# A change to a kernel

A Trainium2 kernel in raw Bass. Each change is traced through the code before it is run; then its result is given, and at the end why.

## The inputs

From the reference program:

~~~python
kernel_name = 'mk_gnn_preln_d4_gnn_r16_55f4eb'
~~~

The reference program's inputs, by name, type and shape:

~~~text
x: float32 [6250, 128]
src: int32 [200000]
dst: int32 [200000]
L0_gnn_W: float32 [128, 128]
L0_gnn_b: float32 [128]
L1_gnn_W: float32 [128, 128]
L1_gnn_b: float32 [128]
L2_gnn_W_in: float32 [128, 128]
L2_gnn_b_in: float32 [128]
L2_gnn_W_out: float32 [128, 128]
L2_gnn_b_out: float32 [128]
L2_gnn_w_ih: float32 [384, 256]
L2_gnn_w_hh: float32 [384, 128]
L2_gnn_b_ih: float32 [384]
L2_gnn_b_hh: float32 [384]
L3_gnn_W1: float32 [128, 128]
L3_gnn_a1_src: float32 [4, 32]
L3_gnn_a1_dst: float32 [4, 32]
L3_gnn_b1: float32 [128]
L3_gnn_g1: float32 [128]
L3_gnn_beta1: float32 [128]
L3_gnn_W2: float32 [128, 128]
L3_gnn_a2_src: float32 [4, 32]
L3_gnn_a2_dst: float32 [4, 32]
L3_gnn_b2: float32 [128]
L3_gnn_g2: float32 [128]
L3_gnn_beta2: float32 [128]
~~~

## The kernel

This version passes the check below. Parts that the changes do not touch are left out, as marked.

~~~python
import concourse.bass as bass
from concourse import mybir
from contextlib import ExitStack
def gnn_kernel(nc, a, out):
    f32, bf16, f32r = mybir.dt.float32, mybir.dt.bfloat16, mybir.dt.float32r
    i32, u32, i16, u16 = mybir.dt.int32, mybir.dt.uint32, mybir.dt.int16, mybir.dt.uint16
    ALU, ACT, AX = mybir.AluOpType, mybir.ActivationFunctionType, mybir.AxisListType
    ds = bass.ds
    P = 128
    N, D = a["x"].shape
    E = a["src"].shape[0]
    NB = -(-N // P)
    NP = NB * P
    TAIL = N - (NB - 1) * P
    H, FH = a["L3_gnn_a1_src"].shape
    EPS = 1e-5
    SLOPE = 0.2
    SPLIT = 3
    HALF = 2
    RW = D + 2 * H
    SW = D + H
# ... lines 22 to 26 left out
    PER_BANK = 3
# ... lines 28 to 30 left out
    assert RT % 2 == 0
    NCH = RT // 2
    CK = 2 * P
    MID = OT // 2
    STAIR = OT + 24
    GR = -(-NCH // 2)
    PB = 7
    NPB = NB // PB
    assert PB * NPB == NB
    SLOTS = GR * NPB
    SHARE = 10
    LW = 2 * P
    KEYS = OVR * P
    SORT = 1 << 18
    SC = SORT // P
    EP = 125
    EC = E // EP
    assert EP * EC == E
    BT = 32
    BATCHES = -(-E // (P * BT))
# ... lines 51 to 56 stand in the diff
    NCB = NB // CB
    NO_ROW = TILES * P
    def dram(name, shape, dt):
        return nc.dram_tensor(name, shape, dt, kind="Internal").ap()
    key_d = dram("keys", [KEYS], i32)
    src_d = dram("sources", [KEYS], i32)
    list_d = dram("edge_rows", [OVR + 1, LW], f32)
    count_d = dram("counts", [NCH, P, NB * CK], bf16)
    x2_d = dram("node_parts", [NP, HALF * D], f32)
    reset_d = dram("segment_resets", [OVR, P], f32)
    plane_d = dram("score_planes", [4 * OT, P, 2, P], f32)
    place_d = dram("segment_places", [P, OVR], bf16)
    other_d = dram("gather_rows", [P, TILES], u32)
    group_d = dram("group_resets", [H, OVR + 2], f32)
    xs_d = dram("x_spill", [P, NB * D], f32)
    scr_d = [dram(f"sort_scratch{t}", [SORT], f32) for t in range(2)]
    table_d = [dram(f"table{k}", [NP, RW], f32) for k in range(2)]
    bias_d = dram("segment_terms", [OVR * P + NP, H], f32)
    rows_d = dram("degree_rows", [2, 2, NP], f32)
    sums_d = dram("segment_sums", [TILES * P + 1, RW], f32)
    ctx = ExitStack()
    with ctx:
# ... lines 79 to 84 left out
        arena = sb("arena", [P, 40064], f32)
# ... lines 86 to 88 left out
        def AR(lo, n):
            return arena[:, lo:lo + n]
# ... lines 91 to 94 left out
        AT = AR(25088, 6400)
        O3 = AR(36864, OT * 192).bitcast(bf16).rearrange("p (q t f) -> p q t f", t=SPLIT, f=D)
# ... lines 97 to 136 left out
        source = list_rows[:, :, 0:P]
# ... lines 138 to 147 left out
        PARTS = ((0, 24), (24, NB))
        HALVED = (((0, 12), (12, 24)), ((24, 36), (36, NB)))
        CO = [c for c in range(NCH) if c > MID] + [c for c in range(MID + 1)]
        GW = 4
        GROUPS = -(-NB // GW)
        inv_wide = [AR(1024 * t, 1024).rearrange("p (k n) -> p k n", k=2) for t in range(2)]
        has_wide = rounded("has_wide", [P, 2, 512], 34688)
        degree_rows = AR(39360, 2 * P)[0:2 * NB]
        aT = [AR(2048 + 1024 * t, 1024).rearrange("p (k n) -> p k n", k=2) for t in range(2)]
        rz = [AR(4096 + 1024 * t, 1024).rearrange("p (k n) -> p k n", k=2) for t in range(2)]
        normed_rows = AT[:, 0:NP].rearrange("p (b f) -> p b f", f=D)
        norm_work = AR(35712, CB * D).rearrange("p (b f) -> p b f", f=D)
        hT0 = [AR(36608 + 384 * t, 384) for t in range(3)]
        hT, nn, gt, new = ([AR(6144 + 1024 * v + 512 * t, 512) for t in range(2)] for v in range(4))
        TAB = AR(13056, NB * RW).rearrange("p (b f) -> p b f", f=RW)
        ring = [AR(4352 * t, 4352).rearrange("p (g r) -> p g r", r=RW) for t in range(RING)]
        onehot = AR(19720, BT * P).rearrange("p (g d) -> p g d", d=P)
        out_rows = AR(23816, 4352).rearrange("p (g r) -> p g r", r=RW)
        PA = 31
# ... lines 167 to 172 stand in the diff
        PARTED = [slice(b, min(b + 7, hi)) for lo, hi in ((0, PA), (PA, NB)) for b in range(lo, hi, 7)]
        def parted(blk):
            home = blk.start >= PA
            return parts3[home][:, blk.start - PA * home:blk.stop - PA * home, :, :]
        raw, seg_max, weight = (AR(32520 + P * t, P) for t in range(3))
        lined = AR(32904, P)
        chunk_terms = AR(34320, H * P)
        chunk_resets = AR(34832, P)
        chunk_planes = AR(34960, H * P).rearrange("p (h e) -> p h e", h=H)
        plane_in = [AR(35848 + 260 * t, 260) for t in range(2)]
        first_al = AR(40000, OT * H).rearrange("p (q h) -> p q h", h=H)
        hT3 = [AR(6664 + 384 * t, 384) for t in range(3)]
        first_term = AR(19720, OT * RW).rearrange("p (q f) -> p q f", f=RW)
        own = AR(0, NB * RW).rearrange("p (b f) -> p b f", f=RW)
        far_part = AR(8432, OT * (RW + 1)).rearrange("p (q f) -> p q f", f=RW + 1)
        group_max = AR(28168, OVR)[0:H]
        ACC = AR(20216, NB * (RW + 1)).rearrange("p (b f) -> p b f", f=RW + 1)
        far_hot = AR(26932, LOW * P).rearrange("p (s n) -> p s n", n=P)
        UA = AR(26932, NP).rearrange("p (b f) -> p b f", f=D)
# ... lines 192 to 275 left out
        source_in = [vec[:, 2 * t:2 * t + 2, :].bitcast(bf16) for t in range(2)]
        block_at = shift[:, :].bitcast(bf16).rearrange("p (t e) -> p t e", t=2)
        third_source = hot_at
# ... lines 279 to 281 left out
        PS = ctx.enter_context(nc.psum_tensor("PS", [P, 8, 512], f32))
# ... lines 283 to 285 left out
        for name in ["edges_loaded", "vec_loaded", "x_loaded", "const_ready",
# ... lines 287 to 297 left out
                     "table_ready", "table_stored", "bias_set", "first_rows", "chunk_in", "chunk_done", "plane_stored", "scores_lined", "rows_in_0", "rows_in_1",
# ... lines 299 to 301 left out
                     "pick_hot", "pick_used", "rows_picked", "far_clear", "far_in0", "far_in1", "far_turned", "group_done", "far_back",
# ... lines 303 to 308 left out
        def need(eng, name, value):
            if not (isinstance(value, int) and value <= 0):
                eng.wait_ge(s[name], value)
# ... lines 312 to 354 left out
        GPB = -(-BT // PER_BANK)
# ... lines 356 to 358 left out
        PIECES = ((0, 12), (12, 24), (24, BT))
# ... lines 360 to 365 left out
        HALVES = (range(0, 4), range(4, NCB))
        def blocks_of(i):
            return slice(CB * HALVES[i][0], CB * HALVES[i][-1] + CB)
        def chunk_of(g):
            return min(PER_BANK * g + PER_BANK - 1, NB - 1) // CB
        def last_group(c):
            return (CB * c + CB - 1) // GW
        def projected(g):
            return [u for u in range(XG) if last_group(chunk_of(u)) + 3 == g]
        STORED = ((0, 8), (8, 11), (11, XG))
        PER_LAYER = 16 * len(STORED) + 16
        def stored(j):
            return PER_LAYER * j + 16 * len(STORED)
        def due(c, lag):
            def at(g):
                return min(chunk_of(min(g + (lag > 1), XG - 1)) + lag, NCB)
            return [g for g in range(XG) if at(g) == c]
        LOW_HOT = 12
        def low_sums(c):
# ... lines 385 to 401 stand in the diff
        @block.sync
        def _(sp):
            sp.dma_start(dst_i, a["dst"].rearrange("(p j) -> p j", p=EP)).then_inc(s["edges_loaded"], 16)
            sp.dma_start(next_key[0:EP - 1, :], a["dst"].rearrange("(p j) -> p j", p=EP)[1:EP, 0:2])\
              .then_inc(s["edges_loaded"], 16)
            sp.wait_ge(s["pad_ready"], 9)
            sp.dma_start(key_d[E:KEYS].rearrange("(p j) -> p j", p=112), pad_k).then_inc(s["pad_stored"], 16)
            sp.dma_start(src_d[E:KEYS].rearrange("(p j) -> p j", p=112), pad_s).then_inc(s["pad_stored"], 16)
            sp.dma_start(list_d[0:1, :], pad_row).then_inc(s["list_stored"], 16)
            sp.dma_start(X[:, 0:NB - 1, :], a["x"][0:(NB - 1) * P, :].rearrange("(b p) f -> p b f", p=P))\
              .then_inc(s["x_loaded"], 16)
            sp.dma_start(X[0:TAIL, NB - 1, :], a["x"][(NB - 1) * P:N, :]).then_inc(s["x_loaded"], 16)
            sp.wait_ge(s["listed"], 1)
            sp.wait_ge(s["pad_stored"], 32)
            sp.dma_start(kchunk, key_d.rearrange("(q p e) -> p q e", p=P, e=P)).then_inc(s["chunk_loaded"], 16)
            sp.dma_start(schunk, src_d.rearrange("(q p e) -> p q e", p=P, e=P)).then_inc(s["chunk_loaded"], 16)
            for n, name in enumerate(vec_names):
                sp.dma_start(vec[:, n, :], a[name].partition_broadcast(P)).then_inc(s["vec_loaded"], 16)
            for k, name in enumerate(col_names):
# ... lines 421 to 460 left out
            for k in range(3):
                for m in range(SLOTS):
# ... lines 463 to 469 left out
                    if k == 0 and 14 <= m < 14 + H:
                        for x in range(4):
                            sp.dma_start(plane_d.rearrange("(q x) (h t) c e -> x h t q c e", x=4, h=H)[x, m - 14, :, :, 0, :],
                                         same[BT * x:BT * x + BT, :, :]).then_inc(s["segs_stored"], 16)
# ... lines 474 to 512 left out
            def store_table(j, x):
                lo, hi = (min(PER_BANK * u, NB) for u in STORED[x])
                sp.wait_ge(s["table_ready"], XG * j + STORED[x][1])
                sp.dma_start(table_d[j][P * lo:P * hi, :].rearrange("(b p) f -> p b f", p=P), TAB[:, lo:hi, :])\
                  .then_inc(s["table_stored"], 16)
            for j in range(2):
# ... lines 519 to 522 left out
                    sp.dma_start(xs_d, X[:, :, :].rearrange("p b f -> p (b f)")).then_inc(s["x_moved"], 16)
                store_table(j, 2)
                if j == 0:
                    sp.wait_ge(s["segs_stored"], 16 * (4 + 4 * H))
                    sp.dma_start(places, place_d).then_inc(s["segs_loaded"], 16)
                    sp.dma_start(other, other_d).then_inc(s["segs_loaded"], 16)
                sp.wait_ge(s["bias_set"], 16 * NB * (j + 1))
                def load_chunk(q):
                    need(sp, "chunk_done", OT * j + q)
                    sp.dma_start(chunk_terms, bias_d[P * q * P:P * (q + 1) * P, :].rearrange("(t e) h -> t (e h)", e=P))\
                      .then_inc(s["chunk_in"], 16)
                    sp.dma_start(chunk_resets, reset_d[P * q:P * (q + 1), :]).then_inc(s["chunk_in"], 16)
                def store_chunk(q):
                    sp.wait_ge(s["chunk_done"], OT * j + q + 1)
                    for x in range(4):
                        sp.dma_start(plane_d[4 * q + x, :, 1, :].rearrange("(h t) e -> t h e", h=H),
                                     chunk_planes[BT * x:BT * x + BT, :, :]).then_inc(s["plane_stored"], 16)
                def terms(k):
                    n = BATCHES * j + k
                    need(sp, "logits", n - 1)
# ... lines 543 to 561 stand in the diff
                terms(0)
                terms(1)
                for k in range(BATCHES):
                    n = BATCHES * j + k
                    by_tile = sums_d[BT * k * P:BT * (k + 1) * P, :].rearrange("(t e) w -> e t w", e=P)
                    sp.wait_ge(s["tops_in"], n + 1)
                    if k == BATCHES - 1:
                        for lo, hi in PIECES[:-1]:
                            sp.wait_ge(s["sums_taken"], GPB * n + hi // PER_BANK)
                            sp.dma_start(by_tile[:, lo:hi, :], out_rows[:, lo:hi, :]).then_inc(s[f"sums_stored{n % 2}"], 16)
                    sp.wait_ge(s["sums_taken"], GPB * (n + 1))
                    sp.dma_start(far[BT * k % P:BT * k % P + BT, BT * k // P, :], out_rows[0:1, :, :])\
                      .then_inc(s[f"far_in{n % 2}"], 16)
                    lo = PIECES[-1][0] if k == BATCHES - 1 else 0
                    sp.dma_start(by_tile[:, lo:BT, :], out_rows[:, lo:BT, :]).then_inc(s[f"sums_stored{n % 2}"], 16)
                    if k % 4 == 0 and k // 4 + 1 < OT and k + 4 < BATCHES:
                        load_chunk(k // 4 + 1)
                    if k % 4 == 1 and k // 4 + 1 < OT and k + 3 < BATCHES:
                        store_chunk(k // 4 + 1)
                    if k + 2 < BATCHES:
                        terms(k + 2)
                    if k + 3 < BATCHES:
                        sources(k + 3)
                    if k == BATCHES - 2:
                        sp.dma_start(group_reset, group_d).then_inc(s["group_in"], 16)
                        sp.wait_ge(s["rows_picked"], picked_ahead(j, BATCHES))
                        sp.dma_start(TAB, table_d[j].rearrange("(b p) f -> p b f", p=P)).then_inc(s["table_stored"], 16)
            sp.wait_ge(s["rows_picked"], picked_ahead(1, BATCHES))
# ... lines 590 to 598 left out
        def _(pool):
# ... lines 600 to 605 left out
            g_.memset(pad_row[:, 0:P], float(NO_KEY)).then_inc(s["pad_ready"], 1)
            g_.memset(bias_fill, FAR).then_inc(s["pad_ready"], 1)
            g_.memset(no_sums[:, 0:SW], 0.0).then_inc(s["pad_ready"], 1)
            g_.memset(no_sums[:, SW:RW], FAR).then_inc(s["pad_ready"], 1)
# ... lines 610 to 756 left out
            for q in range(OT):
                g_.indirect_dma_start(out=O2[:, q, :, :].bitcast(f32).rearrange("p t f -> p (t f)"), out_offset=None, in_=x2_d[:, :],
                                      in_offset=bass.IndirectOffsetOnAxis(ap=first_idx[:, q:q + 1], axis=0))\
                  .then_inc(s["far_rows"], 16)
            pool.wait_ge(s["fills_stored"], 144)
            for j in range(2):
                for b in range(NB):
                    if b % PER_BANK == 0:
                        pool.wait_ge(s["table_ready"], XG * j + b // PER_BANK + 1)
                    g_.indirect_dma_start(out=bias_d[:, :],
                                          out_offset=bass.IndirectOffsetOnAxis(ap=bias_idx[:, b:b + 1], axis=0),
                                          in_=TAB[:, b, SW:RW], in_offset=None).then_inc(s["bias_set"], 16)
                pool.wait_ge(s["table_stored"], stored(j))
                for q in range(OT):
                    g_.indirect_dma_start(out=first_term[:, q, :], out_offset=None, in_=table_d[j][:, :],
                                          in_offset=bass.IndirectOffsetOnAxis(ap=first_idx[:, q:q + 1], axis=0))\
                      .then_inc(s["first_rows"], 16)
                if j == 0:
                    pool.wait_ge(s["segs_loaded"], 32)
                for k in range(BATCHES):
# ... lines 777 to 782 stand in the diff
                            pool.wait_ge(s["pick_used"], picked_ahead(j, k - 1) + PAUSES.index(i) + 1)
                        g_.indirect_dma_start(out=ring[n % RING][:, i, :], out_offset=None, in_=table_d[j][:, :],
                                              in_offset=bass.IndirectOffsetOnAxis(ap=other[:, t:t + 1], axis=0))\
                          .then_inc(s[f"rows_in_{n % RING}"], 16)
                for b in range(2):
                    pool.wait_ge(s[f"sums_stored{b}"], 16 * stores(j, b))
                    pool.wait_ge(s[f"far_in{b}"], 16 * done_batches(j, b))
                for b in range(NB):
                    g_.indirect_dma_start(out=own[:, b, :], out_offset=None, in_=sums_d[:, :],
                                          in_offset=bass.IndirectOffsetOnAxis(ap=sum_idx[:, OT + b:OT + b + 1], axis=0))\
                      .then_inc(s[f"own_in{int(b // CB in HALVES[1])}"], 16)
        @block.scalar
        def _(act):
            c_ = nc.scalar
            def turn_keys(j):
                act.wait_ge(s["tr_rows"], j + 1)
                if j >= 2:
                    act.wait_ge(s["cmp_ready"], 8 * (j - 1))
                c_.activation(keysT[j % 2].rearrange("p x r -> p (x r)"), PS[:, 6 + j % 2, 0:P].bitcast(bf16), ACT.Copy)\
                  .then_inc(s["keys_turned"], 1)
            turn_keys(0)
            for j in range(RT):
                for g in range(8):
# ... lines 806 to 809 left out
                    at = 16 * (m % 16)
                    c_.activation(AB[c % 2][:, :, at:at + 16].rearrange("p s (k r) -> p s k r", k=2),
# ... lines 812 to 967 left out
            for j in range(2):
                act.wait_ge(s["table_ready"], XG * (j + 1))
                act.wait_ge(s["x_moved"], 16)
                for blk in PARTED:
                    c_.activation(parted(blk)[:, :, 0, :], TAB[:, blk, 0:SW], ACT.Copy).then_inc(s["part_hi"], 1)
# ... lines 973 to 976 left out
                def take_sums(n):
# ... lines 978 to 980 left out
                    for g in range(0, BT, PER_BANK):
                        m = GPB * n + g // PER_BANK
                        width = min(PER_BANK, BT - g)
                        act.wait_ge(s["seg_sums"], m + 1)
                        c_.activation(out_rows[:, g:g + width, 0:SW],
                                      PS[:, 4 + m % 2, 0:width * SW].rearrange("p (t f) -> p t f", f=SW), ACT.Copy)\
                          .then_inc(s["sums_taken"], 1)
                for k in range(BATCHES):
# ... lines 989 to 991 left out
                    act.wait_ge(s[f"rows_in_{n % RING}"], 16 * rows_through(n))
                    need(act, "rows_picked", picked_ahead(j, k + 1))
                    need(act, "scores_turned", n)
                    c_.activation(lined.rearrange("p (h g) -> p g h", h=H), ring[n % RING][:, :, D:SW], ACT.Copy)\
# ... lines 996 to 1002 left out
                    c_.activation(ring[n % RING][:, :, D:SW], PS[:, 2, 0:H * BT].rearrange("p (h t) -> p t h", h=H), ACT.Copy)\
# ... lines 1004 to 1008 left out
                    c_.activation(out_rows[:, :, SW:RW], PS[:, 1, 0:H * BT].rearrange("p (h t) -> p t h", h=H), ACT.Copy)\
# ... lines 1010 to 1017 left out
                for i in range(2):
                    act.wait_ge(s["top_logit"], 2 * j + i + 1)
                    part = tops[:, :, blocks_of(i), :]
                    c_.activation(part, part, ACT.Exp).then_inc(s["top_weight"], 1)
# ... lines 1022 to 1038 left out
        def _(pe):
# ... lines 1040 to 1053 left out
            def turn(j, slot, ring):
                pe.wait_ge(s["picked"], j + 1)
                need(pe, "keys_turned", j - 1)
                at = PS[:, 6 + slot, 0:P].bitcast(bf16)
                t_.transpose(at[:, 0:P], kb[slot], ident16[:, :])
                t_.transpose(at[:, P:2 * P], grow[ring][:, P + 64:LW].bitcast(bf16), ident16[:, :]).then_inc(s["tr_rows"], 1)
# ... lines 1060 to 1094 left out
            def tables_behind(t):
# ... lines 1096 to 1100 left out
                if t == 3:
                    pe.wait_ge(s["turn_src"], 2)
                    pe.wait_ge(s["segs_ready"], 1)
                    for q in range(OT):
                        last = t_.transpose(PSf[:, 2048 + q * P:2048 + (q + 1) * P], source[:, q, :], ident[:, :])
# ... lines 1106 to 1147 left out
            def stair(k, t, tile):
                pe.wait_ge(s["stair_hot"], STAIR * k + t + 1)
                need(pe, "stair_added", STAIR * k + t - 3)
                for part in range(SPLIT):
                    last = t_.matmul(PS[:, 4 + t % 4, 0:CK], O3[:, ds(tile, 1), part, :].rearrange("p o f -> p (o f)"), hots[t % 4],
                                     start=(part == 0), stop=(part == SPLIT - 1))
# ... lines 1154 to 1162 left out
            def aggregate(k, own, weight=None):
                if k == 0:
                    pe.wait_ge(s["vec_loaded"], 16 * WEIGHTS)
                for m in range(SLOTS):
                    g, p = m // NPB, m % NPB
                    piece_rows(k, m, own)
                    if k == 0:
                        for t, at in ((2, 11), (3, 14), (4, 17), (5, 20)):
                            if m == at:
# ... lines 1172 to 1195 left out
            for m, (v, c, s_) in enumerate(LOADS):
# ... lines 1197 to 1205 left out
                for h in range(2):
# ... lines 1207 to 1210 left out
                    for b in range(lo, hi, 4):
# ... lines 1212 to 1215 left out
                        for t in range(HALF):
                            row = O2[:, j, t, :] if j < OT else X2[:, j - OT, t, :]
                            last = t_.matmul(PS[:, bank, 0:w * P].rearrange("p (s l) -> p s l", l=P), row,
# ... lines 1219 to 1229 left out
            def cell_gates(g):
# ... lines 1231 to 1235 left out
                for at, lo, alone in ((7, 2 * D, True), (4, 0, False), (5, D, False)):
                    t_.matmul(PS[:, at, 0:w], whh[:, lo:lo + D], h1, start=True, stop=alone)
                pe.wait_ge(s[f"cell_in{g % 2}"], 64 * (g // 2 + 1))
                for x, at in enumerate((4, 5, 6)):
                    t_.matmul(PS[:, at, 0:w], gate_bias[x], has_wide[:, g % 2, 0:w], start=(at == 6), stop=False)
                for k in range(2):
                    pe.wait_ge(s["gru_aT"], 2 * g + k + 1)
                    for at, lo in ((4, 0), (6, 2 * D), (5, D)):
                        last = t_.matmul(PS[:, at, 0:w], wih[:, k, lo:lo + D], aT[g % 2][:, k, 0:w], start=False,
# ... lines 1245 to 1311 left out
            def turn_scores(n):
                pe.wait_ge(s["scores_lined"], n + 1)
                need(pe, "scores_taken", n)
                t_.transpose(PS[:, 0, 0:P], lined, ident[:, :]).then_inc(s["scores_turned"], 1)
            def turn_weights(n):
                pe.wait_ge(s["weights"], n + 1)
                need(pe, "weighed", 4 * n)
                need(pe, "tops_in", n)
                t_.transpose(PS[:, 2, 0:P], weight, ident[:, :]).then_inc(s["weights_turned"], 1)
                t_.transpose(PS[:, 1, 0:P], seg_max, ident[:, :]).then_inc(s["tops_turned"], 1)
            def segment_sums(n):
                for g in range(BT):
                    m = GPB * n + g // PER_BANK
                    if g % PER_BANK == 0:
                        need(pe, "sums_taken", m - 1)
                    if g % 8 == 0:
                        pe.wait_ge(s["hot_ready"], 4 * n + g // 8 + 1)
                        pe.wait_ge(s["weighed"], 4 * n + g // 8 + 1)
                    last = t_.matmul(sums_bank(n, g), onehot[:, g, :], ring[n % RING][:, g, 0:SW], start=True, stop=True)
# ... lines 1331 to 1344 stand in the diff
                for b in range(2):
                    pe.wait_ge(s[f"far_in{b}"], 16 * done_batches(j, b))
                for q in range(OT):
                    last = t_.transpose(PSf[0:H, q * P:(q + 1) * P], far[:, q, SW:RW], ident[:, :])
                last.then_inc(s["far_turned"], 1)
                pe.wait_ge(s["group_done"], j + 1)
                for q in range(OT):
                    last = t_.transpose(PS[:, 4, q * H:(q + 1) * H], group_max[:, q * P:(q + 1) * P], ident[0:H, 0:H])
                last.then_inc(s["far_back"], 1)
                pe.wait_ge(s["far_ready"], j + 1)
                for t in range(LOW):
                    if t % 16 == 0:
                        pe.load(low_regs, low_qi[0:1, t:t + 16])
                        tiles = [pe.snap(r, min_val=0, max_val=OT - 1) for r in low_regs]
                    c = t // PER_BANK
                    if t % LOW_HOT == 0:
                        pe.wait_ge(s["low_hot"], -(-LOW // LOW_HOT) * j + t // LOW_HOT + 1)
                    if t < NB:
                        if t % PER_BANK == 0 and c >= 7:
                            pe.wait_ge(s[f"low_copied{(c - 7) % 2}"], low_copied(j, c - 7))
                        at = PS[:, c % 7, t % PER_BANK * (RW + 1):(t % PER_BANK + 1) * (RW + 1)]
                    else:
                        if t == NB:
                            for x in range(2):
                                pe.wait_ge(s[f"low_copied{x}"], low_copied(j, XG - 1 - (XG - 1 - x) % 2))
                        need(pe, "low_added", (OT - 1) * j + t - NB - 6 if t - NB >= 7 else (OT - 1) * j)
                        at = PS[:, (t - NB) % 7, 0:RW + 1]
                    last = t_.matmul(at, far_hot[:, t, :], far_part[:, ds(tiles[t % 16], 1), :].rearrange("p o f -> p (o f)"),
                                     start=True, stop=True)
                    if t >= NB - 1 or t % PER_BANK == PER_BANK - 1:
                        last.then_inc(s["low_sums"], 1)
            def column_sums(view, name, j):
                for c in range(NCB):
                    pe.wait_ge(s[name], NCB * j + c + 1)
                    lo, hi = CB * c, min(CB * c + CB, NB - 1)
                    for b in range(lo, hi, 4):
                        w = min(4, hi - b)
                        t_.matmul(PS[:, 7, 0:w * D], ones[:, :], view[:, b:b + w, :].rearrange("p b f -> p (b f)"),
                                  start=(b == 0), stop=False)
                t_.matmul(PS[:, 7, 0:D], ones[0:TAIL, :], view[0:TAIL, NB - 1, :], start=False, stop=True)\
                  .then_inc(s["bn_sum"], 1)
            pe.wait_ge(s["vec_loaded"], 16 * WEIGHTS)
# ... lines 1387 to 1392 stand in the diff
                        segment_sums(n - 1)
                    turn_scores(n)
                    if 0 < k < BATCHES - 1:
                        segment_sums(n - 1)
                    turn_weights(n)
                    if k + 1 < BATCHES:
                        pick_rows(j, k + 1)
                segment_sums(BATCHES * (j + 1) - 1)
                far_groups(j)
                column_sums(UA, "added", j)
                column_sums(UB, "bn_squared", j)
        @block.vector
        def _(dve):
            v_ = nc.vector
            chained = [0]
            def link(ins):
                chained[0] += 1
                ins.then_inc(s["dve_chain"], 1)
                dve.wait_ge(s["dve_chain"], chained[0])
# ... lines 1412 to 1451 left out
            link(v_.tensor_tensor(first_lo, iota_row[:, :].unsqueeze(1).broadcast_to([P, OT, P]),
                                  first_f[:, 1, :].unsqueeze(2).broadcast_to([P, OT, P]), ALU.is_equal))
            link(v_.tensor_tensor(first_blk, iota_row[:, 0:NB].unsqueeze(1).broadcast_to([P, OT, NB]),
                                  first_f[:, 0, :].unsqueeze(2).broadcast_to([P, OT, NB]), ALU.is_equal))
            dve.sem_inc(s["hist_src"])
            link(v_.tensor_copy(match[:, OT:RT], node_id[:, :]))
            link(v_.tensor_scalar(first_idx[:, :], first, float(NP - 1), None, ALU.min))
# ... lines 1459 to 1463 left out
            total, upto, before = (cnt[:, t, 0:NB] for t in (1, 2, 3))
            link(v_.tensor_copy(total, PS[:, 1, 0:NB]))
            link(v_.tensor_tensor_scan(upto, total, total, 0.0, ALU.add, ALU.max))
            link(v_.tensor_tensor(before, upto, total, ALU.subtract))
            link(v_.tensor_tensor(before, before, PS[:, 2, 0:NB], ALU.add))
            link(v_.tensor_copy(row_idx[:, OT:RT], before))
# ... lines 1470 to 1480 left out
            link(v_.tensor_scalar(stair_c[:, :], stair_c[:, :], float(CK), None, ALU.mult))
            link(v_.tensor_scalar(stair_q[:, :], stair_q[:, :], float(OT - 1), None, ALU.min))
            link(v_.tensor_tensor(pick, iota_row[:, 0:OT].unsqueeze(1).broadcast_to([P, 40, OT]),
                                  stair_q[:, :].unsqueeze(2).broadcast_to([P, 40, OT]), ALU.is_equal))
# ... lines 1485 to 1494 left out
            link(v_.tensor_scalar(last_f[:, :], last_f[:, :], float(NB - 1), None, ALU.min))
# ... lines 1496 to 1498 left out
            link(v_.tensor_scalar(low_q[:, :], low_q[:, :], float(OT - 1), None, ALU.min))
# ... lines 1500 to 1502 left out
            link(v_.tensor_tensor(pick_low, iota_row[:, 0:OT].unsqueeze(1).broadcast_to([P, 64, OT]),
                                  low_q[:, :].unsqueeze(2).broadcast_to([P, 64, OT]), ALU.is_equal))
            link(v_.tensor_tensor(pick_low, pick_low, first.unsqueeze(1).broadcast_to([P, 64, OT]), ALU.mult))
            link(v_.tensor_reduce(low_rel[:, :], pick_low, AX.X, ALU.add))
            link(v_.scalar_tensor_tensor(low_rel[:, :], low_b[:, :], -float(P), low_rel[:, :], ALU.mult, ALU.add))
# ... lines 1508 to 1510 left out
            def pick_row(j):
# ... lines 1512 to 1518 left out
                v_.scalar_tensor_tensor(kb[j % 2], keys, match[:, j:j + 1], grow[j % 4][:, P:P + 64].bitcast(bf16),
                                        ALU.is_equal, ALU.mult).then_inc(s["picked"], 1)
            pick_row(0)
            for j in range(RT):
# ... lines 1523 to 1525 left out
                for v in range(4):
                    need(dve, "row_sums", 2 * (4 * j + v - 1))
                    blk, lo = (keysT[j % 2][:, x, 32 * v:32 * v + 32].unsqueeze(1) for x in range(2))
                    v_.tensor_tensor(OHlo[v % 2], iotarep, lo.broadcast_to([P, P, 32]), ALU.is_equal)\
                      .then_inc(s["cmp_ready"], 1)
                    v_.tensor_tensor(OHsb[v % 2], iotarep[:, 1:NB + 1, :], blk.broadcast_to([P, NB, 32]), ALU.is_equal)\
                      .then_inc(s["cmp_ready"], 1)
            link(v_.tensor_scalar(lower[:, 0:NB], cnt[:, 3, 0:NB], float(P), -float(P), ALU.mult, ALU.add))
            link(v_.tensor_tensor(lower[:, 0:NB], lower[:, 0:NB], less[:, :], ALU.add))
            link(v_.tensor_scalar(lower[:, 0:NB], lower[:, 0:NB], 0.0, None, ALU.max))
            link(v_.memset(lower[:, NB:NB + 1], float(E)))
# ... lines 1537 to 1602 left out
            def tables_behind(t):
                if t == -2:
                    link(v_.tensor_scalar(valid[:, 0, :], deg[:, :], 1.0, None, ALU.min))
                    link(v_.tensor_scalar(valid[:, 1, :], less[:, :], float(P), None, ALU.is_lt))
# ... lines 1607 to 1610 left out
                    link(v_.tensor_scalar(stat[:, 2, :], lower[:, 0:NB], -float(OVR * P), None, ALU.add))
# ... lines 1612 to 1614 left out
                    link(v_.tensor_scalar(bias_idx[:, :], stat[:, 2, :], float(OVR * P), None, ALU.add))
                    link(v_.tensor_scalar(stat[:, 2, :], lower[:, 0:NB], -float(NO_ROW), None, ALU.add))
                    link(v_.tensor_tensor(stat[:, 2, :], stat[:, 2, :], valid[:, 1, :], ALU.mult))
                    link(v_.tensor_scalar(sum_idx[:, OT:RT], stat[:, 2, :], float(NO_ROW), None, ALU.add))
                    link(v_.tensor_scalar(sum_idx[:, 0:OT], tile_id[:, :], float(P), float(NO_ROW), ALU.mult, ALU.min))
                by_place = iota_row[:, :].unsqueeze(1).broadcast_to([P, OT, P])
                if t == -1:
# ... lines 1622 to 1624 left out
                    link(v_.tensor_tensor(same[:, :, 1:P], keys[:, :, 1:P], keys[:, :, 0:P - 1], ALU.is_equal))
# ... lines 1626 to 1631 left out
                if t == 1:
                    link(v_.scalar_tensor_tensor(source, list_rows[:, :, P:P + 64].bitcast(bf16), float(P),
                                                 list_rows[:, :, P + 64:LW].bitcast(bf16), ALU.mult, ALU.add))
                    link(v_.tensor_scalar(source, source, -float(P), 0.0, ALU.add, ALU.max))
# ... lines 1636 to 1646 left out
                if t == 4:
# ... lines 1648 to 1651 left out
                    link(v_.tensor_tensor(group_same[:, 1:OVR], group_first[:, 1:OVR], group_first[:, 0:OVR - 1], ALU.is_equal))
# ... lines 1653 to 1677 left out
            def take_group(k, g):
# ... lines 1679 to 1685 left out
                if lo < hi:
                    if lo == OT:
                        dve.wait_ge(s["sums_clear"], k + 1)
                    part = AT[:, (lo - OT) * P:(hi - OT) * P]
                    link(v_.tensor_tensor(part, part, bank[:, (lo - 4 * g) * P:(hi - 4 * g) * P], ALU.add))
# ... lines 1691 to 1696 left out
            def split_tiles(k, g):
                tiles = min(4, OT - 4 * g)
                src = PS[:, g % 2, 0:tiles * P].rearrange("p (q f) -> p q f", f=D)
                parts = [O3[:, 4 * g:4 * g + tiles, x, :] for x in range(SPLIT)]
# ... lines 1701 to 1705 left out
            def make_step(k, t):
                need(dve, "stair_sums", STAIR * k + t - 3 if t >= 4 else 0)
                v_.tensor_scalar(hots[t % 4], iota256[:, :], stair_rel[:, t:t + 1], None, ALU.is_equal).then_inc(s["stair_hot"], 1)
            def add_step(k, t, col):
                dve.wait_ge(s["stair_sums"], STAIR * k + t + 1)
                part = AT[:, ds(col, CK)]
                v_.tensor_tensor(part, part, PS[:, 4 + t % 4, 0:CK], ALU.add).then_inc(s["stair_added"], 1)
                dve.wait_ge(s["stair_added"], STAIR * k + t + 1)
            def sums_of(k, take=None):
                for m in range(SLOTS):
# ... lines 1716 to 1718 left out
                    if k == 0:
                        if 3 <= m < NMG - 1:
                            norm_parts(0, "low", m + 1)
                        for t, at in ((-2, 7), (-1, 9), (0, 10), (1, 11), (2, 14), (3, 17), (4, 20), (5, 23)):
                            if m == at:
# ... lines 1724 to 1908 left out
                need(dve, "plane_stored", 64 * (OT * j + q))
                link(v_.tensor_copy(chunk_terms[:, 0:H], first_al[:, q, :]))
                by_head = chunk_terms.rearrange("p (e h) -> p h e", h=H)
                for h in range(H):
                    last = v_.tensor_tensor_scan(chunk_planes[:, h, :], chunk_resets, by_head[:, h, :], FAR, ALU.add, ALU.max)
                last.then_inc(s["chunk_done"], 1)
            def make_hot(n, k):
                for x in range(4):
                    need(dve, "seg_sums", GPB * (n - 1) + (8 * x + 7) // PER_BANK + 1 if n else 0)
                    t = BT * k + 8 * x
                    v_.tensor_tensor(onehot[:, 8 * x:8 * x + 8, :], PS[:, 3, 0:P].unsqueeze(1).broadcast_to([P, 8, P]),
                                     places[:, t:t + 8].unsqueeze(2).broadcast_to([P, 8, P]), ALU.is_equal)\
                      .then_inc(s["hot_ready"], 1)
            def weigh(n):
                dve.wait_ge(s["weights_in"], n + 1)
                for x in range(4):
                    feats = ring[n % RING][:, 8 * x:8 * x + 8, 0:D].rearrange("p g (h f) -> p g h f", f=FH)
                    by_tile = PS[:, 2, 0:H * BT].rearrange("p (h t) -> p t h", h=H)[:, 8 * x:8 * x + 8, :]
                    v_.tensor_tensor(feats, feats, by_tile.unsqueeze(3).broadcast_to([P, 8, H, FH]), ALU.mult)\
# ... lines 1928 to 1947 stand in the diff
                n = BATCHES * j + k
                dve.wait_ge(s["pick_used"], p + 1)
                if k >= RING:
                    dve.wait_ge(s["seg_sums"], GPB * (n - RING + 1))
                v_.tensor_reduce(ring[n % RING][:, BT - picks(k) + t, 0:SW],
                                 PS[:, 6 + p % 2, 0:SPLIT * SW].rearrange("p (t f) -> p f t", f=SW), AX.X, ALU.add)\
                  .then_inc(s["rows_picked"], 1)
            pick_list = [(j, k, t) for j in range(2) for k in range(BATCHES) for t in range(picks(k))]
            col_low = [dve.alloc_register(f"dve_low{t}") for t in range(OT - 1)]
            def far_groups(j):
                dve.wait_ge(s["sums_taken"], GPB * BATCHES * (j + 1))
                dve.wait_ge(s["group_in"], 16 * (j + 1))
                dve.wait_ge(s["far_turned"], j + 1)
                link(v_.tensor_tensor_scan(group_max, group_reset[:, 0:OVR], PSf[0:H, 0:OVR], FAR, ALU.add, ALU.max))
                link(v_.tensor_tensor_scan(group_max[:, ::-1], group_reset[:, 1:OVR + 1][:, ::-1], group_max[:, ::-1], FAR,
                                           ALU.add, ALU.max))
                dve.sem_inc(s["group_done"])
                dve.wait_ge(s["tops_in"], BATCHES * (j + 1))
                for b in range(2):
# ... lines 1967 to 1970 left out
                link(v_.tensor_tensor(far_w[:, :, :], far[:, :, SW:RW], most, ALU.subtract))
                dve.sem_inc(s["far_logit"])
                link(v_.tensor_tensor(far_part[:, :, SW:RW], most, is_first[:, :].unsqueeze(2).broadcast_to([P, OT, H]), ALU.mult))
# ... lines 1974 to 1978 left out
                link(v_.tensor_tensor(far_part[:, :, D:SW], far[:, :, D:SW], far_w[:, :, :], ALU.mult))
# ... lines 1980 to 1982 left out
                def steps_hot(lo):
                    hi = min(lo + LOW_HOT, LOW)
                    v_.tensor_tensor(far_hot[:, lo:hi, :], PS[:, 7, 0:P].unsqueeze(1).broadcast_to([P, hi - lo, P]),
                                     low_rel[:, lo:hi].unsqueeze(2).broadcast_to([P, hi - lo, P]), ALU.is_equal)\
# ... lines 1987 to 1998 left out
                for t in range(OT - 1):
                    dve.wait_ge(s["low_sums"], (XG + OT - 1) * j + XG + t + 1)
                    part = ACC[:, ds(blocks[t], 1), :]
                    v_.tensor_tensor(part, part, PS[:, t % 7, 0:RW + 1].unsqueeze(1), ALU.add).then_inc(s["low_added"], 1)
                    dve.wait_ge(s["low_added"], (OT - 1) * j + t + 1)
            def combine(j):
                def logits_of(i):
# ... lines 2006 to 2009 left out
                    link(v_.tensor_tensor(t[:, 1], ACC[:, blk, SW:RW], found.unsqueeze(2).broadcast_to([P, width, H]), ALU.add))
                    link(v_.tensor_tensor(t[:, 0], TAB[:, blk, D:SW], TAB[:, blk, SW:RW], ALU.add))
# ... lines 2012 to 2014 left out
                    link(v_.tensor_tensor(high, high, own[:, blk, SW:RW], ALU.max))
                    link(v_.tensor_tensor(t[:, 0], own[:, blk, SW:RW], high, ALU.subtract))
                    link(v_.tensor_tensor(t[:, 1:3], t[:, 1:3], high.unsqueeze(1).broadcast_to([P, 2, width, H]), ALU.subtract))
                    dve.sem_inc(s["top_logit"])
                def weights_of(i):
# ... lines 2020 to 2022 left out
                    link(v_.tensor_tensor(high, own[:, blk, D:SW], t[:, 0], ALU.mult))
                    link(v_.tensor_tensor(high, high, t[:, 2], ALU.add))
                    link(v_.tensor_tensor(ACC[:, blk, D:SW], ACC[:, blk, D:SW], t[:, 1], ALU.mult))
                    link(v_.tensor_tensor(high, high, ACC[:, blk, D:SW], ALU.add))
# ... lines 2027 to 2041 left out
                dve.wait_ge(s["table_stored"], PER_LAYER * (j + 1))
# ... lines 2043 to 2049 left out
                        weights_of(1)
            v_.memset(far[:, OT - 1, 0:SW], 0.0).then_inc(s["far_clear"], 1)
            v_.memset(far[:, OT - 1, SW:RW], FAR).then_inc(s["far_clear"], 1)
            dve.wait_ge(s["segs_loaded"], 32)
            for t in range(2):
                link(v_.memset(plane_in[t][:, P:P + 2], FAR))
            for j in range(2):
                dve.wait_ge(s["table_ready"], XG * (j + 1))
                link(v_.tensor_copy(PS[:, 3, 0:P], iota_row[:, :]))
                def low(c):
                    blk = PARTED[c]
                    dve.wait_ge(s["part_mid"], part_count(j, c + 1))
                    v_.tensor_tensor(parted(blk)[:, :, 2, :], work3[c % 2][:, 0:blk.stop - blk.start, :], parted(blk)[:, :, 1, :],
                                     ALU.subtract).then_inc(s["parts_ready"], 1)
                for c, blk in enumerate(PARTED):
                    dve.wait_ge(s["part_hi"], 3 * NMG + part_count(j, c + 1))
                    need(dve, "parts_ready", 3 * NMG + part_count(j, c - 1) if c >= 2 else 0)
                    v_.tensor_tensor(work3[c % 2][:, 0:blk.stop - blk.start, :], TAB[:, blk, 0:SW], parted(blk)[:, :, 0, :], ALU.subtract)\
                      .then_inc(s["rest"], 1)
                    if c >= 1:
# ... lines 2070 to 2079 stand in the diff
                for k in range(BATCHES):
                    n = BATCHES * j + k
                    if k == BATCHES - 1:
                        make_hot(n, k)
                    score(n)
                    if k < BATCHES - 1:
                        make_hot(n, k)
                    weigh(n)
                    if k + 1 < BATCHES:
                        for t in range(picks(k + 1)):
                            place_rows(j, k + 1, t)
                            ahead = picked_ahead(j, k + 1) + t + 2
                            if ahead < picked_ahead(j, BATCHES):
                                spot(ahead)
                            if t == 0 and k % 4 == 1 and k + 3 < BATCHES:
                                chunk(j, k // 4 + 1)
                far_groups(j)
                combine(j)
                sums = PS[:, 7, :].rearrange("p (k f) -> p f k", f=D)
# ... lines 2099 to 2158 left out
~~~

## The check

Each version is built for the chip and then run in the instruction-level simulator with its race detector on. The run must end, and the outputs must be finite and agree with the reference within bounds. A version can fail by a data race, a semaphore race, a deadlock, NaN or inf, wrong values, a read of memory that it has not written, or a refusal by the build. The simulator fills memory that was never written with NaN and refuses most reads of bytes that still belong to an earlier tile. The race detector takes semaphore waits and drains, with what follows from them, as order. Queue order serves between TensorE's matmuls and transposes, except in the row-tile case below; on another engine it does not order a compute instruction's write after an earlier compute instruction's read, whatever the distance. It also counts as data races, when nothing orders them, two engines on one PSUM bank and 32-partition quadrant, reads included; two matmuls from different row tiles of one tiling mode into one bank and quadrant; and two Pool instructions in which different Q7 cores both read or both write the same 16 partitions, the cores being counted from each operand's start partition. A wait on an engine's compute instruction covers its earlier compute instructions. Most reads of SBUF or PSUM bytes last written under another tensor's name are refused, padding included.

## Change 1, to the kernel above

~~~diff
--- before.py
+++ after.py
@@ -51,6 +51,7 @@
     TILES = BATCHES * BT
     RING = 3
     SLOTS_OF_PICKS = 2
+    EARLY_PICKS = 6
     PAUSES = (10, 20)
     LOW = OT + NB - 1
     CB = 7
@@ -167,6 +168,8 @@
         parts3 = (X[:, :, :].rearrange("p b f -> p (b f)")[:, 0:PA * 198].bitcast(bf16).rearrange("p (b t f) -> p b t f", t=SPLIT, f=SW),
                   AR(28168, (NB - PA) * 198).bitcast(bf16).rearrange("p (b t f) -> p b t f", t=SPLIT, f=SW))
         spots = [AR(13056 + 3136 * t, 3136).bitcast(bf16).rearrange("p (b e) -> p b e", e=P) for t in range(SLOTS_OF_PICKS)]
+        early_spots = [AR(lo, 3136).bitcast(bf16).rearrange("p (b e) -> p b e", e=P)
+                       for lo in (4352 * (2 % RING), 4352 * ((BATCHES + 2) % RING), 23816)]
         work3 = [AR(21488 + 924 * t, 924).rearrange("p (b f) -> p b f", f=SW) for t in range(2)]
         def parts_of(b):
             return parts3[b >= PA][:, b - PA * (b >= PA), :, :]
@@ -385,17 +388,23 @@
             width = min(PER_BANK, NB - PER_BANK * c)
             return PS[:, c % 7, 0:width * (RW + 1)].rearrange("p (b f) -> p b f", f=RW + 1)
         def picks(k):
-            return 3 if k >= 1 else 0
+            return 3 if k >= 1 else EARLY_PICKS
         def picked_ahead(j, k):
             return sum(picks(x) for x in range(BATCHES)) * j + sum(picks(x) for x in range(k))
         def gathered(k):
             return BT - picks(k)
         def rows_through(n):
             return sum(gathered(x % BATCHES) for x in range(n % RING, n + 1, RING))
-        def picked_to(j, k):
-            return (BATCHES - 1) * j + k
+        UNITS = BATCHES + 1
+        def unit_of(j, k, t):
+            return UNITS * j + (t // 3 if k == 0 else k + 1)
         def part_count(j, c):
             return len(PARTED) * j + c
+        def spot_home(p):
+            j, p = divmod(p, picked_ahead(1, 0))
+            if p < EARLY_PICKS:
+                return early_spots[2 if p % 2 else j]
+            return spots[p % 2]
         def sums_bank(k, g):
             m = GPB * k + g // PER_BANK
             return PS[:, 4 + m % 2, (g % PER_BANK) * SW:(g % PER_BANK + 1) * SW]
@@ -543,19 +552,18 @@
                     sp.wait_ge(s["plane_stored"], 64 * (OT * j + k // 4 + 1))
                     sp.dma_start(plane_in[n % 2].rearrange("p (c e) -> p c e", c=2)[:, :, 0:P], plane_d[k])\
                       .then_inc(s[f"terms_in{n % 2}"], 16)
-                def sources(k):
-                    i = picked_to(j, k)
-                    before = (j, k - 2) if k > 2 else (j - 1, BATCHES - 3 + k)
-                    need(sp, "pick_hot", picked_ahead(*before) + 1 if i >= 3 else 0)
-                    if picks(k) == 3 and i >= 3:
-                        sp.wait_ge(s["pick_hot"], picked_ahead(*before) + 3)
-                    for t in range(picks(k)):
-                        row = 1 + BT * k + BT - picks(k) + t
-                        home = source_in[i % 2][:, t, :] if t < 2 else third_source[:, i % 2, :]
+                def sources(k, part=0):
+                    u = unit_of(j, k, 3 * part)
+                    need(sp, "pick_hot", 3 * (u - 1))
+                    for t in range(3):
+                        row = 1 + BT * k + BT - picks(k) + 3 * part + t
+                        home = source_in[u % 2][:, t, :] if t < 2 else third_source[:, u % 2, :]
                         sp.dma_start(home, list_d[row, P:LW].bitcast(bf16).partition_broadcast(P))\
-                          .then_inc(s[f"source_in{i % 2}"], 16)
+                          .then_inc(s[f"source_in{u % 2}"], 16)
                 load_chunk(0)
                 sp.wait_ge(s["far_clear"], 2)
+                sources(0)
+                sources(0, 1)
                 sources(1)
                 sources(2)
                 store_chunk(0)
@@ -777,6 +785,8 @@
                     n = BATCHES * j + k
                     if k >= RING:
                         pool.wait_ge(s["seg_sums"], GPB * (n - RING + 1))
+                    if k == 2:
+                        pool.wait_ge(s["pick_used"], picked_ahead(j, 1))
                     for i in range(gathered(k)):
                         t = BT * k + i
                         if k >= RING and i in PAUSES:
@@ -1331,14 +1341,14 @@
                     if g % PER_BANK == PER_BANK - 1 or g == BT - 1:
                         last.then_inc(s["seg_sums"], 1)
             def pick_rows(j, k):
-                if k == 1:
+                if k == 0:
                     pe.wait_ge(s["parts_ready"], 3 * NMG + part_count(j, len(PARTED)))
                 for t in range(picks(k)):
                     p = picked_ahead(j, k) + t
                     need(pe, "rows_picked", p - 1)
                     pe.wait_ge(s["pick_hot"], p + 1)
                     for b in range(NB):
-                        last = t_.matmul(PS[:, 6 + p % 2, 0:SPLIT * SW], spots[p % 2][:, b, :], parts_of(b).rearrange("p t f -> p (t f)"),
+                        last = t_.matmul(PS[:, 6 + p % 2, 0:SPLIT * SW], spot_home(p)[:, b, :], parts_of(b).rearrange("p t f -> p (t f)"),
                                          start=(b == 0), stop=(b == NB - 1))
                     last.then_inc(s["pick_used"], 1)
             def far_groups(j):
@@ -1387,6 +1397,7 @@
             for j in range(2):
                 if j == 1:
                     project(j)
+                pick_rows(j, 0)
                 for k in range(BATCHES):
                     n = BATCHES * j + k
                     if k == BATCHES - 1:
@@ -1928,20 +1939,21 @@
                       .then_inc(s["weighed"], 1)
             def spot(p):
                 j, k, t = pick_list[p]
-                i = picked_to(j, k) - 1
-                source = source_in[(i + 1) % 2]
+                u = unit_of(j, k, t)
+                t = t % 3
+                source = source_in[u % 2]
                 if t == 0:
-                    dve.wait_ge(s[f"source_in{(i + 1) % 2}"], 16 * picks(k) * (i // 2 + 1))
+                    dve.wait_ge(s[f"source_in{u % 2}"], 48 * (u // 2 + 1))
                     link(v_.scalar_tensor_tensor(block_at, source[:, :, P:2 * P], node_id[:, 0:1], source[:, :, 0:P],
                                                  ALU.is_equal, ALU.mult))
                 if t == 2:
-                    third = third_source[:, (i + 1) % 2, :]
+                    third = third_source[:, u % 2, :]
                     link(v_.scalar_tensor_tensor(third_at, third[:, P:2 * P], node_id[:, 0:1], third[:, 0:P],
                                                  ALU.is_equal, ALU.mult))
                 at = block_at[:, t, :] if t < 2 else third_at
                 need(dve, "pick_used", p - 1)
                 for b in range(NB):
-                    last = v_.tensor_scalar(spots[p % 2][:, b, :], at, float(b + 1), None, ALU.is_equal)
+                    last = v_.tensor_scalar(spot_home(p)[:, b, :], at, float(b + 1), None, ALU.is_equal)
                 last.then_inc(s["pick_hot"], 1)
             def place_rows(j, k, t):
                 p = picked_ahead(j, k) + t
@@ -2070,10 +2082,14 @@
                         low(c - 1)
                 low(len(PARTED) - 1)
                 dve.wait_ge(s["parts_ready"], 3 * NMG + part_count(j, len(PARTED)))
-                dve.wait_ge(s["bias_set"], 16 * NB * (j + 1))
-                dve.wait_ge(s["table_stored"], stored(j))
                 for x in range(2):
-                    spot(picked_ahead(j, 1) + x)
+                    spot(picked_ahead(j, 0) + x)
+                for t in range(EARLY_PICKS):
+                    place_rows(j, 0, t)
+                    if t == EARLY_PICKS - 2:
+                        dve.wait_ge(s["bias_set"], 16 * NB * (j + 1))
+                        dve.wait_ge(s["table_stored"], stored(j))
+                    spot(picked_ahead(j, 0) + t + 2)
                 dve.wait_ge(s["first_rows"], 16 * OT * (j + 1))
                 link(v_.tensor_copy(first_al, first_term[:, :, SW:RW]))
                 chunk(j, 0)
~~~

### Trace

1. Hunks in order.
 - Constant `EARLY_PICKS = 6`.
 - `early_spots`: three arena views of 3136 words.
 - `picks(0)` becomes 6; `unit_of` replaces `picked_to`; `spot_home` chooses the one-hot buffer.
 - SP `sources(k, part)`: homes `source_in`/`third_source`, semaphores `source_in0/1`, a `pick_hot` wait; two new calls.
 - Pool: a `pick_used` wait at k == 2.
 - PE: `pick_rows` waits `parts_ready` at k == 0 and reads `spot_home(p)`, banks 6 and 7; new call before the batch loop.
 - DVE `spot`: new unit and count, writes `spot_home(p)`.
 - DVE prologue: six picks before the chunk work, with the `bias_set` and `table_stored` waits moved.

2. Sizes. 3136 words are 6272 bf16 = 49 × 128, so NB = 49. 4352 / 32 gives RW = 136, so D = 128, H = 4, SW = 132, XG = 17. From `first_al` and `O3` against `degree_rows`, OT = 13. KEYS = 212992; E = 200000 fits EP = 125 and the 112-way pad split (12992 = 112 × 116), so BATCHES = 49. Picks per layer: 6 + 48 × 3 = 150 and UNITS = 50, so pick p is unit p // 3 throughout, and p's parity is the same in both layers.

3. Early homes. 4352 × (2 % 3) = 8704..11840 for j = 0; 51 % 3 = 0 gives 0..3136 for j = 1; the shared one is 23816..26952. All lie inside the 40064-word arena. TAB is 13056..19720, `first_term` 19720..21488, `work3` 21488..23336 and `parts3[1]` 28168..31732: no overlap. The shared home lies on `out_rows`; the other lies on the ring slot of batch k = 2.

4. Can Pool gather over an early home? In layer 0, n = 0, 1, 2 fill slots 0, 1, 2, and home 8704 is slot 2. In layer 1, n = 49, 50, 51 fill slots 1, 2, 0, and home 0 is slot 0. Only k = 2 collides, and it first waits `pick_used` ≥ `picked_ahead(j, 1)`, 6 or 156. PE's last early matmul raises that. Closed.

5. Can ACT write `out_rows` while PE still reads the odd early picks? Batch 0 first runs `need(act, "rows_picked", picked_ahead(j, k + 1))`, now 6 and 156. Each `rows_picked` follows DVE's wait on `pick_used`, so all six reads are complete. Both `out_rows` writes, the tops copy and `take_sums`, come later in ACT's program. Closed.

6. Source homes. `sources(0)` is u = 0, part 1 is u = 1, `sources(1)` u = 2, `sources(2)` u = 3. The wait is 3(u − 1): 0, 0, 3, 6. Home u % 2 was last used by unit u − 2, whose third hot is count 3(u − 1). Layer 1: u = 50 waits 147, u = 51 waits 150, both right. Semaphore: 48 per unit, `48 * (u // 2 + 1)`; u = 50 expects 26 × 48 after 25 even units and its own. The next unit of a parity is issued only after the earlier count was consumed, so the full count cannot be met by later increments. Layer 0 writes the same `vec` and `hot_at` bytes at the same point in SP's program as `sources(1)` and `sources(2)` did; `far_clear` precedes them.

7. Rows. k = 0 reads list rows 1 + 26 + 3·part + t, 27 to 32, which are tiles 26 to 31 because row 0 is padding. `place_rows` writes ring rows BT − 6 + t, 26 to 31; Pool gathers 0 to 25. `rows_through` counts 26 for batch 0 through `gathered(x % BATCHES)`. Every row has one writer, and columns 0:SW cover the D:SW that ACT reads.

8. DVE, first trips. `spot(0)` and `spot(1)` write both homes. `place_rows(0)` waits `pick_used` 1, then `spot(2)` may overwrite the home of p = 0. `place_rows(1)` waits 2, then `spot(3)` rewrites `block_at`. Could `spot(1)` still be reading `block_at`, queue order being insufficient? `pick_used` 2 comes after PE's wait for `pick_hot` 2, so that read is complete. `third_at` is rewritten at `spot(5)`, after `place_rows(3)` and `pick_used` 4. Closed.

9. Entering `spots` over TAB. t = 4 waits `bias_set` and `table_stored` before `spot(6)`, the first write at 13056. ACT's TAB reads are covered by `part_hi`/`part_mid`; DVE's own `rest` reads are covered through ACT's `part_mid` and the `parts_ready` wait. `spot(7)` follows. The chunk work follows and does not need either wait earlier.

10. Do the moved waits leave an early write unordered against outstanding DMAs? `spot(0)` waits `source_in0`, and SP issues that DMA only after `sp.wait_ge(s["bias_set"], 16 * NB * (j + 1))`, which follows Pool's `fills_stored` wait. Of the DMAs behind the two moved waits, only the table stores can be outstanding, and they read TAB, untouched until p = 6. The 20-word overlap with UA (26932..26952) in layer 1: PE's projection reads precede `table_ready`, on which DVE waits. Lines that may move UA by DMA are left out; the printed ones show none crossing this point.

11. PSUM. Early picks use banks 6 and 7. Before p = 0, PE waits the full `parts_ready`, which follows DVE's earlier bank reads and, through `part_hi`/`part_mid`, ACT's. `need(pe, "rows_picked", p - 1)` frees the bank of p − 2. In layer 1, p = 150 needs 149. The column sums of the previous layer on bank 7 are read before the new table exists. Bank 3 is DVE's `iota` copy; banks 4 and 5 are idle. The accumulation group is 49 matmuls, `start` on b = 0. Closed.

12. Deadlock. SP reaches `sources(0)` after Pool's biases, needing the tables and DVE's `far_clear`. DVE then needs units 0 and 1; SP's `sources(1)` needs hot 3, `sources(2)` hot 6, both before `spot(6)` and `spot(7)` are the last prologue items. `spot(6)` needs `sources(1)`, which has only hot 3 ahead of it. `store_chunk(0)` then waits for DVE's `chunk(j, 0)`, whose `chunk_terms` and `chunk_resets` `load_chunk(0)` fetched. PE's `pick_rows(j, 0)` needs only DVE. Pool's k = 2 wait needs PE alone, with the gathers of k = 0 and 1 already issued.

13. Steady state. At batch k DVE's t = 0 trip runs `spot(3(k+2)+2)`, raising `pick_hot` to 3k + 9; SP's `sources(k + 3)` has u = k + 4 and waits exactly 3k + 9. t = 1 opens unit k + 3, loaded by `sources(k + 2)`, issued a batch earlier or in the prologue. Last: k = 47 places 147 to 149, `ahead` stops below 150, and SP reloads TAB after `rows_picked` 150.

14. Reads of batch 0's placed rows: ACT waits `rows_picked` 6, PE follows through `scores_lined` and `weighed`, and DVE's `weigh` through `weights_in`. Ring writes for k = 0 in layer 1 fall at 7888..8704, over part of old `far_part`, whose PE reads ended before the layer-1 table. Closed.

15. No fault was found. The riskiest new access is the odd early one-hot on `out_rows`, closed by ACT's `rows_picked` wait; next is the ring-slot home, closed by Pool's `pick_used` wait at k == 2. The residue is unseen arena users in the left-out lines. The forecast is a pass.

Verdict before the run: it passes the check (chance of passing: 87 in 100).

### Result

The version passed the check. It also gave the right result on a Trainium2 chip.

## Why change 1 passed

A near version failed with a data race:

~~~text
RaceCondition: Single-core race (core 0)
WRITE(arena) without proper synchronization with prior op WRITE(arena) which is DVE instruction #11652, but this WRITE is only synchronized with DVE instructions through #11533. The current op is SDMA packets on SWDGE queue 0 (qPoolDynamic) engines 0,1,2,3,4,5,6,7,8,9,10,11,12,13,14,15 (#1694 on engine 0).
[cut]
~~~

From that version to this one:

~~~diff
--- before.py
+++ after.py
@@ -169,5 +169,6 @@
                   AR(28168, (NB - PA) * 198).bitcast(bf16).rearrange("p (b t f) -> p b t f", t=SPLIT, f=SW))
         spots = [AR(13056 + 3136 * t, 3136).bitcast(bf16).rearrange("p (b e) -> p b e", e=P) for t in range(SLOTS_OF_PICKS)]
-        early_spots = [AR(lo, 3136).bitcast(bf16).rearrange("p (b e) -> p b e", e=P) for lo in (8704, 23816)]
+        early_spots = [AR(lo, 3136).bitcast(bf16).rearrange("p (b e) -> p b e", e=P)
+                       for lo in (4352 * (2 % RING), 4352 * ((BATCHES + 2) % RING), 23816)]
         work3 = [AR(21488 + 924 * t, 924).rearrange("p (b f) -> p b f", f=SW) for t in range(2)]
         def parts_of(b):
@@ -401,6 +402,8 @@
             return len(PARTED) * j + c
         def spot_home(p):
-            homes = early_spots if p % picked_ahead(1, 0) < EARLY_PICKS else spots
-            return homes[p % 2]
+            j, p = divmod(p, picked_ahead(1, 0))
+            if p < EARLY_PICKS:
+                return early_spots[2 if p % 2 else j]
+            return spots[p % 2]
         def sums_bank(k, g):
             m = GPB * k + g // PER_BANK
~~~

The easiest place to break is the even early one-hot home, which shares arena words with a gather ring slot. Slots go by `n % RING`, and with `BATCHES` = 49 the two layers start on different slots: layer 0 fills 0, 1, 2; layer 1 (n = 49, 50, 51) fills 1, 2, 0.

Pool's first `pick_used` wait in a layer stands at `k == 2`; the others come at `k >= RING`. The home must therefore be the slot that k = 2 fills: word 8704 in layer 0, word 0 in layer 1. `4352 * (2 % RING)` and `4352 * ((BATCHES + 2) % RING)` give these, and `spot_home` selects by `j`. PE raises `pick_used` after waiting `pick_hot`, so the Pool wait covers both DVE's writes and PE's reads.

The near version kept 8704 in both layers. In layer 1 that slot is gathered at k = 1 (n = 50), before the wait. The message reports a SWDGE write to `arena` after DVE write #11652, synchronized only through #11533. The pair is likely the layer 1 k = 1 gather and an early `spot` write; the message names no source line.

The deciding rule fits the message: a DMA write needs a wait or an explicit drain, with what follows from them, that covers the earlier engine write to the same bytes. The passing version also gave the right result on the chip; the near version on a chip is not run.

The trace in hindsight. The forecast was right. Step 4 decided it: it computed slots 1, 2, 0 for n = 49, 50, 51 and tied home 0 to the k = 2 wait, exactly the point the near version missed. Step 15 ranked the `out_rows` home above it, but closed both.

Recounted: 25 even units before u = 50, waits of 147 and 150, `pick_hot` 3k + 9, last picks 147 to 149.

Steps 10 and 15 left arena users in omitted lines open; the simulator run settles these for the checker, and the chip run separately gave the right result.

To carry over. When scratch data borrows a slot of a rotating ring under a wait at a fixed batch, compute the slot from the global batch number in every layer, because a batch count that the ring depth does not divide shifts which batch first overwrites it.
